# A change to a kernel

A Trainium2 kernel in raw Bass. Each change is traced through the code before it is run; then its result is given, and at the end why.

## The inputs

From the reference program:

~~~python
kernel_name = 'mk_xattn_ffn_d1_seqx_r4_92d52c'
~~~

The reference program's inputs, by name, type and shape:

~~~text
x: float32 [16, 256, 512]
ctx_2048: float32 [16, 256, 512]
L0_ffn_W1: float32 [2048, 512]
L0_ffn_W2: float32 [512, 2048]
~~~

## The kernel

This version passes the check below. Parts that the changes do not touch are left out, as marked.

~~~python
import concourse.bass as bass
from concourse import mybir
from contextlib import ExitStack
B, S, D = 16, 256, 512
HEADS = 8
DH = S // HEADS
F = 2048
P = 128
TILES = B * S // P
TH = P // DH
NC = D // P
UNITS = NC * TH
FC = F // D
FG = F // P
RING = 4
LOOPS = (TILES - 5) // RING
STACK = 16 * 3
EPS = 1e-5
OFFSET = 1536.0
MAGIC = 1.5 * 2.0 ** 23 + 0x6600
LEVELS = 127.0
SCALE = DH ** -0.5
Q_UP = 2.0
K_UP = 32.0
PLAN = dict(
    key_squares=[-35],
    stats_x=[-34],
    aggregate=[-33],
    all_reduce=[-33],
    rstd=[-31],
    xn=[-29],
    key_scale=[-30],
    kh=[-28],
    qh=[-29],
    kl=[-27],
    ql=[-27],
    maxima=[-21, -20, -19, -18, -17, -16, -15, -14, -13, -12, -11, -10, -9, -8, -7, -6],
    vt=[-7],
    vt_evac=[-7],
    cparts=[-6],
    ct=[-4],
    ct_evac=[-5],
    values=[6, 10, 15, 18],
    sums=[6, 7, 8, 9, 14, 15, 16, 17],
    denominators=[12, 19],
# ... lines 46 to 52 left out
    xn2=[25],
# ... lines 54 to 56 left out
    xqt=[29],
    xqt_evac=[28],
    first=[30, 31, 33, 33],
# ... lines 60 to 63 left out
    hidden_quantise=[35, 36],
    ht=[37, 39],
    ht_evac=[36, 39],
    second=[38, 39, 40, 41],
# ... lines 68 to 82 left out
)
WEIGHTS = dict(
    abs=[-18, -17, -16, -15, -2, -2, 2, 4],
    ones=[-20],
    sum=[-12, 5],
    quantise=[-12, -11, -9, -9, 7, 9, 11, 15],
    groups=[-10, -9, -7, -7, -6, -5, -4, -3, 9, 10, 12, 13, 15, 16, 18, 19],
)
ORDER = {'pool': ['key_rsqrt', 'xn', 'quantise', 'hidden_quantise', 'residual', 'ql', 'finish', 'rstd2', 'rstd',
          'xn2', 'all_reduce', 'sums'],
 'act': ['kh', 'vt_evac', 'tanh', 'ct_evac', 'qh', 'pv_evac', 'ht_evac', 'rescale', 'key_squares', 'xqt_evac',
         'quantise_act'],
 'dve': ['max_read', 'key_scale_b', 'cparts', 'norm2', 'cparts_low', 'aggregate', 'hidden_scale',
         'hidden_scale_b', 'attend', 'hidden_scale_c', 'norm2b', 'absmax2', 'invert_b', 'key_scale',
         'invert_c', 'invert', 'gate', 'hidden_max', 'moments2', 'hidden_scale_d', 'scale2', 'kl', 'scale2_b',
         'moments', 'stats_x'],
 'pe': ['xqt', 'maxima', 'ct', 'values', 'vt', 'first', 'ht', 'second', 'denominators']}
def due(u, step):
    return [(-(at // UNITS), (n,) if len(PLAN[step]) > 1 else ())
            for n, at in enumerate(PLAN[step]) if at % UNITS == u]
REDUCE_MAX = bass.bass_isa.ReduceOp.max
REDUCE_ADD = bass.bass_isa.ReduceOp.add
class Slot:
    def __init__(self, i, b, looped):
        self.i, self.b, self.looped = i, b, looped
    def has(self, off):
        return self.looped or 0 <= RING * self.i + self.b + off < TILES
    def at(self, per_tile, off, more):
        return self.i * (RING * per_tile) + (per_tile * (self.b + off) + more)
    def lap(self, off, each):
        assert not self.looped or self.b + off >= 0
        return self.i * each + each * ((self.b + off) // RING + 1)
    def ring(self, off):
        return (self.b + off) % RING
def wait(engine, sem, slot, per_tile, off, more):
    value = slot.at(per_tile, off, more)
    assert not slot.looped or per_tile * (slot.b + off) + more > 0
    if slot.looped or value > 0:
        engine.wait_ge(sem, value)
def wait_alone(engine, sem, slot, per_tile, off, more, passed):
    wait(engine, sem, slot, per_tile, off, more)
    if slot.looped:
        engine.sem_inc(passed, 1)
def build(nc, x, ctx_in, w1, w2, out):
    f32 = mybir.dt.float32
    f16 = mybir.dt.float16
    ALU = mybir.AluOpType
    ACT = mybir.ActivationFunctionType
    AX = mybir.AxisListType
# ... lines 132 to 138 left out
    with stack:
        def sb(name, shape, dt):
            return stack.enter_context(nc.sbuf_tensor(name, shape, dt))
        def pb(name, shape, dt):
            return stack.enter_context(nc.psum_tensor(name, shape, dt))
        def sem(name):
            return stack.enter_context(nc.semaphore(name))
# ... lines 146 to 151 left out
        kh = sb("kh", [P, 2, D], f16)
# ... lines 153 to 156 left out
        vt = sb("vt", [P, 2, NC, P], f32)
        probs = sb("probs", [P, NC, TH, D], f32)
# ... lines 159 to 163 left out
        xn2 = sb("xn2", [P, D], f32)
        xqt = sb("xqt", [P, NC, P], f16)
# ... lines 166 to 179 left out
        mv1 = sb("mv1", [P, RING, 2], f32)
        sm1 = sb("sm1", [P, RING, 8], f32)
        bn2 = sb("bn2", [P, RING, 6], f32)
        mv2 = sb("mv2", [P, RING, 2], f32)
        sm2 = sb("sm2", [P, RING, 8], f32)
        hmx = sb("hmx", [P, RING, FC], f32)
        sm3 = sb("sm3", [P, RING, 8], f32)
        wst = sb("wst", [P, 2, 12], f32)
        half = sb("half", [P, 1], f32)
        ones = sb("ones", [P, DH], f32)
        idf = sb("idf", [P, P], f32)
        idh = sb("idh", [P, P], f16)
        NEGMU, VEPS, RSTD, KSUM, KLONG, KCLAMP, INVK, ESC = range(8)
        AM, AMC, SQ, HZ = range(3, 7)
        HMAX, HS, HR, QS, FO = range(5)
        def low_half(ap):
            return ap.bitcast(f16).rearrange("p (c two) -> p c two", two=2)[:, :, 0]
        st = [pb(f"st{k}", [P, D], f32) for k in range(2)]
        mxp = [pb(f"mxp{k}", [P, D], f32) for k in range(2)]
        pv = pb("pv", [P, D], f32)
        dn = pb("dn", [P, D], f32)
        bank_a = pb("bank_a", [P, D], f32)
        bank_b = pb("bank_b", [P, D], f32)
        x_loaded = [sem(f"x_loaded{r}") for r in range(RING)]
        c_loaded = [sem(f"c_loaded{r}") for r in range(RING)]
        xr_loaded = [sem(f"xr_loaded{r}") for r in range(2)]
        k_stacked = [sem(f"k_stacked{r}") for r in range(RING)]
        q_stacked = [sem(f"q_stacked{r}") for r in range(RING)]
        c_stacked = [sem(f"c_stacked{r}") for r in range(RING)]
        y_stored = [sem(f"y_stored{r}") for r in range(2)]
        consts = sem("consts")
        consts0 = sem("consts0")
        passed = sem("passed")
        x_k_scales = sem("x_k_scales")
        (X_STATS, X_AGGREGATE, X_MEAN, X_VARIANCE, K_CLAMP, K_EXP, K_LOW) = range(1, 8)
        x_k_operands = sem("x_k_operands")
        (K_LONGEST, Q_RSTD, K_SCALE, Q_NORMED, Q_LOW) = range(1, 6)
        sq_done = sem("sq_done")
        kh_done = sem("kh_done")
        qh_done = sem("qh_done")
        mx_done = sem("mx_done")
        max_done = sem("max_done")
        cpart_done = sem("cpart_done")
        ct_done = sem("ct_done")
        ct_evac = sem("ct_evac")
        vt_done = sem("vt_done")
        vt_evac = sem("vt_evac")
        st_done = sem("st_done")
# ... lines 228 to 243 left out
        (_, _, _, H_PARTS, H_MAX, H_CLAMP, H_INVERTED, H_QUANTISE, H_OUT) = range(1, 10)
# ... lines 245 to 247 left out
        ht_evac = sem("ht_evac")
# ... lines 249 to 253 left out
        w_step = sem("w_step")
        WS = 12
        WG = 2 * NC
        w_sum = sem("w_sum")
        w_t = sem("w_t")
        w_evac = sem("w_evac")
        block = stack.enter_context(nc.Block())
        @block.sync
        def _(sp):
            def load(slot, off):
                r = slot.ring(off)
                wait_alone(sp, vt_evac, slot, 1, off - RING, 1, passed)
                t = slot.at(1, off, 0)
                sp.dma_start(xs[:, r, :], xi_t[t, :, :, :]).then_inc(x_loaded[r], 16)
                sp.dma_start(cs[:, r, :], ci_t[t, :, :, :]).then_inc(c_loaded[r], 16)
            def run(slot, loads=True, extra=None):
                if slot.has(2):
                    r, k = slot.ring(2), slot.ring(2) % 2
                    wait_alone(sp, st_done, slot, UNITS, 2 - RING, UNITS, passed)
                    wait(sp, x_k_scales, slot, K_LOW, 2, K_LOW)
                    for g, part in enumerate((kh, kl, kh)):
                        sp.dma_start(ks[DH * g:DH * (g + 1), r, :, :], part[:, k, :]).then_inc(k_stacked[r], 16)
                    wait(sp, x_k_operands, slot, Q_LOW, 2, Q_LOW)
                    for g, part in enumerate((qh, qh, ql)):
                        sp.dma_start(qs[DH * g:DH * (g + 1), r, :, :], part[:, k, :]).then_inc(q_stacked[r], 16)
                if slot.has(4) and loads:
                    load(slot, 4)
                if extra:
                    extra()
                if slot.has(0):
                    k = slot.ring(0) % 2
                    wait_alone(sp, tokens, slot, T_QUANTISED, -2, RESIDUAL, passed)
                    sp.dma_start(xr[:, k, :], x_t[slot.at(1, 0, 0), :, :]).then_inc(xr_loaded[k], 16)
                if slot.has(1):
                    r, k = slot.ring(1), slot.ring(1) % 2
                    wait(sp, ct_evac, slot, 1, 1, 1)
                    sp.dma_start(qs[3 * DH:3 * DH + 2, r, :, :].rearrange("o h m -> o (h m)"), crow[:, k, :]).then_inc(c_stacked[r], 16)
                if slot.has(-2):
                    wait_alone(sp, y_done, slot, 1, -2, 1, passed)
                    sp.dma_start(o_t[slot.at(1, -2, 0), :, :], ys[:, slot.ring(-2) % 2, :]).then_inc(y_stored[slot.ring(-2) % 2], 16)
            def load_weights(k, q):
                source = w1_v[:, NC * q:NC * (q + 1), :] if k == 0 else w2_v[:, q, :]
                sp.dma_start(wraw[k][:, q * F:(q + 1) * F], source).then_inc(w_loaded[k][q], 16)
# ... lines 297 to 312 left out
            for s in range(2 + RING * LOOPS, TILES + 2):
                run(Slot(LOOPS, s - RING * LOOPS, False))
            for r in range(2):
                sp.wait_ge(y_stored[r], 16 * (TILES // 2 + 1))
        def place(step, n):
            return FINE * PLAN[step][n] + FC * ORDER["pe"].index(step) + n
        FINE = FC * len(ORDER["pe"])
        def uses(*steps):
            return sorted((place(step, n), sem, per_tile, m) for step, n, sem, per_tile, m in steps)
        BANK_A = uses(("ht", 0, ht_evac, 2, 1), ("ht", 1, ht_evac, 2, 2), ("vt", 0, vt_evac, 1, 1),
                      ("ct", 0, ct_evac, 1, 1), ("xqt", 0, xqt_evac, 1, 1),
                      ("first", 1, gate_done, FC, 2), ("first", 3, gate_done, FC, 4))
        BANK_B = uses(("first", 0, gate_done, FC, 1), ("first", 2, gate_done, FC, 3), ("second", 0, y_scaled, 1, 1))
        def bank_free(engine, users, slot, off, at):
            before = []
            for at_user, done, per_tile, m in users:
                laps = (at - at_user - 1) // (FINE * UNITS)
                before.append((at_user + FINE * UNITS * laps, laps, done, per_tile, m))
            for back in range(3):
                for _, laps, done, per_tile, m in sorted(before, key=lambda x: -x[0]):
                    if slot.has(off + laps - back):
                        wait(engine, done, slot, per_tile, off + laps - back, m)
                        return
        @block.gpsimd
        def _(pool):
            pool.memset(idf[:, :], 0.0).then_inc(consts0, 1)
            pool.memset(idh[:, :], 0.0).then_inc(consts0, 1)
            pool.memset(ones[:, :], 1.0).then_inc(consts, 1)
            pool.memset(half[:, :], -0.5).then_inc(consts, 1)
            pool.wait_ge(consts0, 2)
            for m in (idf, idh):
                pool.affine_select(out=m[:, :], in_=m[:, :], compare_op=ALU.not_equal, fill=1.0,
                                   base=0, pattern=[[-1, P]], channel_multiplier=1).then_inc(consts, 1)
            pool.wait_ge(consts, 4)
            def all_reduce(slot, off):
                sm = sm1[:, slot.ring(off), :]
                wait_alone(pool, sq_done, slot, 1, off, 1, passed)
                pool.partition_all_reduce(sm[:, KLONG:KLONG + 1], sm[:, KSUM:KSUM + 1], P, REDUCE_MAX).then_inc(x_k_operands, 1)
            def rstd(slot, off):
                sm = sm1[:, slot.ring(off), :]
                wait_alone(pool, x_k_scales, slot, K_LOW, off, X_VARIANCE, passed)
                pool.tensor_tensor(sm[:, RSTD:RSTD + 1], sm[:, VEPS:VEPS + 1], half[:, :], ALU.pow).then_inc(x_k_operands, 1)
            def key_rsqrt(slot, off):
                sm = sm1[:, slot.ring(off), :]
                wait_alone(pool, x_k_scales, slot, K_LOW, off, K_CLAMP, passed)
                pool.tensor_tensor(sm[:, INVK:INVK + 1], sm[:, KCLAMP:KCLAMP + 1], half[:, :], ALU.pow).then_inc(x_k_operands, 1)
            def normalise(slot, off):
                r, k = slot.ring(off), slot.ring(off) % 2
                sm = sm1[:, r, :]
                wait_alone(pool, x_k_operands, slot, Q_LOW, off, Q_RSTD, passed)
                wait_alone(pool, qh_done, slot, 1, off - 2, 1, passed)
                pool.tensor_scalar(xn[:, k, :], xs[:, r, :], sm[:, NEGMU:NEGMU + 1], sm[:, RSTD:RSTD + 1],
                                   ALU.add, ALU.mult).then_inc(x_k_operands, 1)
            def query_low(slot, off):
                k = slot.ring(off) % 2
                wait_alone(pool, qh_done, slot, 1, off, 1, passed)
                if slot.has(off - 2):
                    pool.wait_ge(q_stacked[slot.ring(off - 2)], slot.lap(off - 2, STACK))
                pool.tensor_tensor(ql[:, k, :], xn[:, k, :], qh[:, k, :], ALU.subtract).then_inc(x_k_operands, 1)
            def pair_sum(slot, off, n):
                pair, h = divmod(n, TH)
                if h == 0:
                    wait_alone(pool, pv_done, slot, NC, off, 2 * pair + 1, passed)
                wait(pool, exp_done, slot, UNITS, off, TH * (2 * pair + 1) + h + 1)
                pool.tensor_tensor(probs[:, 2 * pair, h, :], probs[:, 2 * pair, h, :], probs[:, 2 * pair + 1, h, :],
                                   ALU.add).then_inc(sum_done, 1)
            def residual(slot, off):
                r = slot.ring(off)
                wait_alone(pool, token_scales, slot, T_HIDDEN, off, ATTENDED, passed)
                if not slot.looped and slot.b + off == 0:
                    pool.wait_ge(w_t, 2 * WG)
                pool.wait_ge(xr_loaded[r % 2], slot.i * 32 + 16 * ((slot.b + off) // 2 + 1))
                pool.tensor_tensor(x1[:, r, :], att[:, r % 2, :], xr[:, r % 2, :], ALU.add).then_inc(tokens, 1)
            def rstd2(slot, off):
                sm = sm2[:, slot.ring(off), :]
                wait(pool, token_scales, slot, T_HIDDEN, off, N_VARIANCE)
                pool.tensor_tensor(sm[:, RSTD:RSTD + 1], sm[:, VEPS:VEPS + 1], half[:, :], ALU.pow).then_inc(tokens, 1)
            def normalise2(slot, off):
                r = slot.ring(off)
                sm = sm2[:, r, :]
                wait_alone(pool, tokens, slot, T_QUANTISED, off, N_RSTD, passed)
                pool.tensor_scalar(xn2[:, :], x1[:, r, :], sm[:, NEGMU:NEGMU + 1], sm[:, RSTD:RSTD + 1],
                                   ALU.add, ALU.mult).then_inc(tokens, 1)
            def quantise(slot, off):
                r = slot.ring(off)
                wait_alone(pool, token_scales, slot, T_HIDDEN, off, T_SCALE, passed)
                pool.tensor_scalar(xqm[:, r % 2, :], xn2[:, :], sm2[:, r, SQ:SQ + 1], MAGIC, ALU.mult, ALU.add).then_inc(tokens, 1)
            def hidden_quantise(slot, off, n):
                if n == 0:
                    wait_alone(pool, hidden_scales, slot, H_OUT, off, H_QUANTISE, passed)
                part = hu[:, 2 * n * D:(2 * n + 1) * D]
                pool.tensor_scalar(part, part, sm3[:, slot.ring(off), QS:QS + 1], MAGIC,
                                   ALU.mult, ALU.add).then_inc(hq_done, 1)
            def finish(slot, off):
                r, k = slot.ring(off), slot.ring(off) % 2
                wait_alone(pool, y_scaled, slot, 1, off, 1, passed)
                pool.tensor_tensor(ys[:, k, :], ys[:, k, :], x1[:, r, :], ALU.add).then_inc(y_done, 1)
            def mean_sum(k):
                pool.wait_ge(w_step, WS * k + 1)
                pool.partition_all_reduce(wst[:, k, 5:6], wst[:, k, 4:5], P, REDUCE_ADD).then_inc(w_sum, 1)
            def ones_rows(k):
                pool.wait_ge(x_k_operands, Q_LOW)
                pool.memset(ks[3 * DH:P, :, :, :], -1.0).then_inc(consts, 1)
                pool.wait_ge(consts, 5)
            weights = ([(WEIGHTS["sum"][k], mean_sum, k) for k in range(2)] + [(WEIGHTS["ones"][0], ones_rows, 0)])
            def run(slot):
                steps = {"residual": residual, "rstd2": rstd2, "xn2": normalise2, "quantise": quantise,
                         "hidden_quantise": hidden_quantise, "all_reduce": all_reduce, "rstd": rstd,
                         "key_rsqrt": key_rsqrt, "xn": normalise, "ql": query_low, "finish": finish,
                         "sums": pair_sum}
                for u in range(UNITS):
                    for name in ORDER["pool"]:
                        for off, number in due(u, name):
                            if slot.has(off):
                                steps[name](slot, off, *number)
                    for at, step, *which in weights:
                        if not slot.looped and at == UNITS * slot.b + u:
                            step(*which)
# ... lines 431 to 438 left out
        def _(act):
            def exp(slot, u):
                c, h = divmod(u, TH)
                r = slot.ring(0)
                if u == 0:
                    wait(act, x_k_scales, slot, K_LOW, 0, K_EXP)
                if u == 0 and not slot.looped and slot.b == 0:
                    act.wait_ge(w_t, WG)
                if u % (2 * TH) == 0:
                    wait(act, dn_done, slot, 2, -1, c // 2 + 1)
                wait(act, st_done, slot, UNITS, 0, u + 1)
                act.activation(probs[:, c, h, :], st[u % 2][:, :], ACT.Exp, scale=sm1[:, r, ESC:ESC + 1]).then_inc(exp_done, 1)
            def values_evac(slot, off):
                wait(act, pv_done, slot, NC, off, NC)
                act.copy(pvs[:, slot.ring(off) % 2, :], pv[:, :]).then_inc(pv_evac, 1)
            def key_squares(slot, off):
                r = slot.ring(off)
                act.wait_ge(c_loaded[r], slot.lap(off, 16))
                wait(act, sq_done, slot, 1, off, 0)
                act.activation(squares[:, :], cs[:, r, :], ACT.Square, accum_out=sm1[:, r, KSUM:KSUM + 1]).then_inc(sq_done, 1)
            def key_high(slot, off):
                r, k = slot.ring(off), slot.ring(off) % 2
                if slot.has(off - 2):
                    act.wait_ge(k_stacked[slot.ring(off - 2)], slot.lap(off - 2, STACK))
                wait(act, x_k_operands, slot, Q_LOW, off, K_SCALE)
                act.activation(kh[:, k, :], cs[:, r, :], ACT.Copy, scale=sm1[:, r, INVK:INVK + 1]).then_inc(kh_done, 1)
            def query_high(slot, off):
                k = slot.ring(off) % 2
                if slot.has(off - 2):
                    act.wait_ge(q_stacked[slot.ring(off - 2)], slot.lap(off - 2, STACK))
                wait(act, x_k_operands, slot, Q_LOW, off, Q_NORMED)
                act.copy(qh[:, k, :], xn[:, k, :]).then_inc(qh_done, 1)
            def hidden_evac(slot, off, g):
                wait(act, ht_done, slot, 2, off, g + 1)
                act.activation(hqt[:, FG // 2 * g:FG // 2 * (g + 1), :], bank_a[:, :].bitcast(f16).rearrange("p (c t) -> p c t", t=P),
                               ACT.Copy, bias=-OFFSET).then_inc(ht_evac, 1)
            def hidden_quantise_act(slot, off, n):
                part = hu[:, (2 * n + 1) * D:(2 * n + 2) * D]
                wait(act, hidden_scales, slot, H_OUT, off, H_QUANTISE)
                act.activation(part, part, ACT.Copy, bias=MAGIC, scale=sm3[:, slot.ring(off), QS:QS + 1]).then_inc(hqa_done, 1)
            def values_t_evac(slot, off):
                wait(act, vt_done, slot, 1, off, 1)
                wait(act, pv_done, slot, NC, off - 2, NC)
                act.copy(vt[:, slot.ring(off) % 2, :, :], bank_a[:, :].rearrange("p (c t) -> p c t", t=P)).then_inc(vt_evac, 1)
            def maxima_evac(slot, off):
                wait(act, ct_done, slot, 1, off, 1)
                if slot.has(off - 2):
                    act.wait_ge(c_stacked[slot.ring(off - 2)], slot.lap(off - 2, 16))
                act.copy(crow[:, slot.ring(off) % 2, :], bank_a[0:2 * UNITS, 0:P // 2].bitcast(f16)).then_inc(ct_evac, 1)
            def tokens_evac(slot, off):
                wait(act, xqt_done, slot, 1, off, 1)
                act.activation(xqt[:, :, :], bank_a[:, 0:D // 2].bitcast(f16).rearrange("p (c t) -> p c t", t=P),
                               ACT.Copy, bias=-OFFSET).then_inc(xqt_evac, 1)
            def tanh(slot, off, fc):
                bank = (bank_b, bank_a)[fc % 2]
                wait(act, f1_done, slot, FC, off, fc + 1)
                wait(act, gate_done, slot, FC, off, fc - 1)
                if fc == 0:
                    wait(act, token_scales, slot, T_HIDDEN, off, T_HIDDEN)
                act.activation(th[:, fc % 2, :], bank[:, :], ACT.Tanh,
                               scale=sm2[:, slot.ring(off), HZ:HZ + 1]).then_inc(tanh_done, 1)
            def rescale(slot, off):
                r, k = slot.ring(off), slot.ring(off) % 2
                wait(act, f2_done, slot, FC, off, FC)
                wait(act, hidden_scales, slot, H_OUT, off, H_OUT)
                act.wait_ge(y_stored[k], slot.i * 32 + 16 * ((slot.b + off) // 2 + 1))
                act.activation(ys[:, k, :], bank_b[:, :], ACT.Copy, scale=sm3[:, r, FO:FO + 1]).then_inc(y_scaled, 1)
            def weights_abs(k, q):
                act.wait_ge(w_loaded[k][q], 16)
                if q + k:
                    act.wait_ge(w_abs, NC * k + q)
                act.activation(w2t[:, 0:NC, :], wraw[k][:, q * F:(q + 1) * F].rearrange("p (c d) -> p c d", d=D), ACT.Abs,
                               accum_out=wst[:, k, q:q + 1]).then_inc(w_abs, 1)
            def weights_evac(k, n):
# ... lines 513 to 516 left out
                else:
                    q, g = divmod(n, 2)
                    source = bank_b[:, :].bitcast(f16).rearrange("p (b t) -> p b t", t=P)
                    dst = w2t[:, g * WG:(g + 1) * WG, q * P:(q + 1) * P]
                act.activation(dst, source, ACT.Copy, bias=-OFFSET).then_inc(w_evac, 1)
            weights = ([(WEIGHTS["abs"][NC * k + q], weights_abs, k, q) for k in range(2) for q in range(NC)] +
                       [(WEIGHTS["groups"][WG * k + n], weights_evac, k, n) for k in range(2) for n in range(WG)])
            def run(slot):
                steps = {"pv_evac": values_evac, "ct_evac": maxima_evac, "key_squares": key_squares,
                         "kh": key_high, "qh": query_high, "ht_evac": hidden_evac, "vt_evac": values_t_evac,
                         "xqt_evac": tokens_evac, "tanh": tanh, "rescale": rescale,
                         "quantise_act": hidden_quantise_act}
                for u in range(UNITS):
                    if slot.has(0):
                        exp(slot, u)
                    for name in ORDER["act"]:
                        for off, number in due(u, name):
                            if slot.has(off):
                                steps[name](slot, off, *number)
                    for at, step, *which in weights:
                        if not slot.looped and at == UNITS * slot.b + u:
                            step(*which)
# ... lines 539 to 546 left out
        def _(dve):
            def stats_x(slot, off):
                r = slot.ring(off)
                dve.wait_ge(x_loaded[r], slot.lap(off, 16))
                dve.bn_stats(bn1[:, r, :], xs[:, r, :]).then_inc(x_k_scales, 1)
            def aggregate(slot, off):
                r = slot.ring(off)
                sm = sm1[:, r, :]
                wait_alone(dve, x_k_scales, slot, K_LOW, off, X_STATS, passed)
                dve.bn_aggr(mv1[:, r, :], bn1[:, r, :]).then_inc(x_k_scales, 1)
            def moments(slot, off):
                r = slot.ring(off)
                sm = sm1[:, r, :]
                wait(dve, x_k_scales, slot, K_LOW, off, X_AGGREGATE)
                dve.tensor_scalar(sm[:, NEGMU:NEGMU + 1], mv1[:, r, 0:1], -1.0, None, ALU.mult).then_inc(x_k_scales, 1)
                dve.tensor_scalar(sm[:, VEPS:VEPS + 1], mv1[:, r, 1:2], EPS, Q_UP ** -2, ALU.add, ALU.mult).then_inc(x_k_scales, 1)
            def key_scale(slot, off):
                sm = sm1[:, slot.ring(off), :]
                wait(dve, x_k_operands, slot, Q_LOW, off, K_LONGEST)
                dve.tensor_scalar(sm[:, KCLAMP:KCLAMP + 1], sm[:, KLONG:KLONG + 1], 1e-30, K_UP ** -2, ALU.max, ALU.mult).then_inc(x_k_scales, 1)
            def key_scale_b(slot, off):
                sm = sm1[:, slot.ring(off), :]
                wait(dve, x_k_scales, slot, K_LOW, off, K_CLAMP)
                wait(dve, x_k_operands, slot, Q_LOW, off, K_SCALE)
                dve.scalar_tensor_tensor(out=sm[:, ESC:ESC + 1], in0=sm[:, KCLAMP:KCLAMP + 1], scalar=SCALE / Q_UP, in1=sm[:, INVK:INVK + 1],
                                         op0=ALU.mult, op1=ALU.mult).then_inc(x_k_scales, 1)
            def key_low(slot, off):
                r, k = slot.ring(off), slot.ring(off) % 2
                wait(dve, kh_done, slot, 1, off, 1)
                dve.scalar_tensor_tensor(out=kl[:, k, :], in0=cs[:, r, :], scalar=sm1[:, r, INVK:INVK + 1],
                                         in1=kh[:, k, :], op0=ALU.mult, op1=ALU.subtract).then_inc(x_k_scales, 1)
            def maximum(slot, off, m):
                c, h = divmod(m, TH)
                wait(dve, mx_done, slot, UNITS, off, m + 1)
                dve.reduce_max(mx[:, slot.ring(off), NC * h + c:NC * h + c + 1], mxp[m % 2][:, :], axis=AX.X).then_inc(max_done, 1)
            def maximum_parts(slot, off):
                r = slot.ring(off)
                wait(dve, max_done, slot, UNITS, off, UNITS)
                dve.tensor_copy(cparts[:, r, 0, :], mx[:, r, :]).then_inc(cpart_done, 1)
            def maximum_low(slot, off):
                r = slot.ring(off)
                wait(dve, cpart_done, slot, 2, off, 1)
                dve.tensor_tensor(cparts[:, r, 1, :], mx[:, r, :], cparts[:, r, 0, :], ALU.subtract).then_inc(cpart_done, 1)
            def invert(slot, off):
                wait(dve, dn_done, slot, 2, off, 2)
                dve.transpose(dspread[:, :, :].rearrange("p a b -> p (a b)"), dn[:, :]).then_inc(token_scales, 1)
            def invert_b(slot, off):
                wait(dve, token_scales, slot, T_HIDDEN, off, D_SPREAD)
                dve.reciprocal(rspread[:, :], dspread[:, :, 0]).then_inc(token_scales, 1)
            def invert_c(slot, off):
                wait(dve, token_scales, slot, T_HIDDEN, off, D_INVERTED)
                dve.transpose(rden[:, :], rspread[:, :].unsqueeze(2).to_broadcast([P, D // DH, DH])).then_inc(token_scales, 1)
            def attend(slot, off):
                k = slot.ring(off) % 2
                wait(dve, pv_evac, slot, 1, off, 1)
                wait(dve, token_scales, slot, T_HIDDEN, off, D_BACK)
                dve.tensor_tensor(att[:, k, :], pvs[:, k, :], rden[:, :], ALU.mult).then_inc(token_scales, 1)
            def norm2(slot, off):
                r = slot.ring(off)
                wait(dve, tokens, slot, T_QUANTISED, off, RESIDUAL)
                dve.bn_stats(bn2[:, r, :], x1[:, r, :]).then_inc(token_scales, 1)
            def norm2b(slot, off):
                r = slot.ring(off)
                sm = sm2[:, r, :]
                wait_alone(dve, token_scales, slot, T_HIDDEN, off, N_STATS, passed)
                dve.bn_aggr(mv2[:, r, :], bn2[:, r, :]).then_inc(token_scales, 1)
            def moments2(slot, off):
                r = slot.ring(off)
                sm = sm2[:, r, :]
                wait(dve, token_scales, slot, T_HIDDEN, off, N_AGGREGATE)
                dve.tensor_scalar(sm[:, NEGMU:NEGMU + 1], mv2[:, r, 0:1], -1.0, None, ALU.mult).then_inc(token_scales, 1)
                dve.tensor_scalar(sm[:, VEPS:VEPS + 1], mv2[:, r, 1:2], EPS, None, ALU.add).then_inc(token_scales, 1)
            def absmax2(slot, off):
                sm = sm2[:, slot.ring(off), :]
                wait(dve, tokens, slot, T_QUANTISED, off, N_NORMED)
                dve.tensor_reduce(out=sm[:, AM:AM + 1], in_=xn2[:, :], axis=AX.X, op=ALU.max,
                                  apply_absolute_value=True).then_inc(token_scales, 1)
            def scale2(slot, off):
                sm = sm2[:, slot.ring(off), :]
                wait(dve, token_scales, slot, T_HIDDEN, off, T_MAX)
                dve.tensor_scalar(sm[:, AMC:AMC + 1], sm[:, AM:AM + 1], 1e-5, 1.0 / LEVELS, ALU.max, ALU.mult).then_inc(token_scales, 1)
            def scale2_b(slot, off):
                sm = sm2[:, slot.ring(off), :]
                wait(dve, token_scales, slot, T_HIDDEN, off, T_CLAMP)
                dve.reciprocal(sm[:, SQ:SQ + 1], sm[:, AMC:AMC + 1]).then_inc(token_scales, 1)
                dve.tensor_scalar(sm[:, HZ:HZ + 1], sm[:, AMC:AMC + 1], wst[:, 0, 8:9], None, ALU.mult).then_inc(token_scales, 1)
            def gate(slot, off, fc):
                bank = (bank_b, bank_a)[fc % 2]
                w = slice(fc * D, (fc + 1) * D)
                if fc == 0:
                    wait(dve, ht_done, slot, 2, off - 1, 2)
                wait(dve, tanh_done, slot, FC, off, fc + 1)
                dve.scalar_tensor_tensor(out=hu[:, w], in0=th[:, fc % 2, :], scalar=1.0, in1=bank[:, :],
                                         op0=ALU.add, op1=ALU.mult).then_inc(gate_done, 1)
            def hidden_max(slot, off, fc):
                wait(dve, gate_done, slot, FC, off, fc + 1)
                dve.tensor_reduce(out=hmx[:, slot.ring(off), fc:fc + 1], in_=hu[:, fc * D:(fc + 1) * D], axis=AX.X, op=ALU.max,
                                  apply_absolute_value=True).then_inc(hidden_scales, 1)
            def hidden_scale(slot, off):
                r = slot.ring(off)
                sm = sm3[:, r, :]
                wait(dve, hidden_scales, slot, H_OUT, off, H_PARTS)
                dve.tensor_reduce(out=sm[:, HMAX:HMAX + 1], in_=hmx[:, r, :], axis=AX.X, op=ALU.max).then_inc(hidden_scales, 1)
            def hidden_scale_b(slot, off):
                r = slot.ring(off)
                sm = sm3[:, r, :]
                hz = sm2[:, r, HZ:HZ + 1]
                wait(dve, hidden_scales, slot, H_OUT, off, H_MAX)
                dve.tensor_scalar(sm[:, HS:HS + 1], sm[:, HMAX:HMAX + 1], hz, 1e-5, ALU.mult, ALU.max).then_inc(hidden_scales, 1)
            def hidden_scale_c(slot, off):
                sm = sm3[:, slot.ring(off), :]
                wait(dve, hidden_scales, slot, H_OUT, off, H_CLAMP)
                dve.reciprocal(sm[:, HR:HR + 1], sm[:, HS:HS + 1]).then_inc(hidden_scales, 1)
            def hidden_scale_d(slot, off):
                r = slot.ring(off)
                sm = sm3[:, r, :]
                hz = sm2[:, r, HZ:HZ + 1]
                wait(dve, hidden_scales, slot, H_OUT, off, H_INVERTED)
                dve.tensor_scalar(sm[:, QS:QS + 1], sm[:, HR:HR + 1], LEVELS, hz, ALU.mult, ALU.mult).then_inc(hidden_scales, 1)
                dve.tensor_scalar(sm[:, FO:FO + 1], sm[:, HS:HS + 1], wst[:, 1, 8:9], None, ALU.mult).then_inc(hidden_scales, 1)
            def weights_scale(k):
                w = wst[:, k, :]
                dve.wait_ge(w_abs, NC * (k + 1))
                dve.tensor_reduce(out=w[:, 4:5], in_=w[:, 0:4], axis=AX.X, op=ALU.add).then_inc(w_step, 1)
                dve.wait_ge(w_sum, k + 1)
                dve.tensor_scalar(w[:, 6:7], w[:, 5:6], 1.0 / (F * D), 1e-5, ALU.mult, ALU.max).then_inc(w_step, 1)
                dve.wait_ge(w_step, WS * k + 2)
                dve.reciprocal(w[:, 7:8], w[:, 6:7]).then_inc(w_step, 1)
                dve.tensor_scalar(w[:, 8:9], w[:, 6:7], (0.5, 1.0 / LEVELS)[k], None, ALU.mult).then_inc(w_step, 1)
            def weights_quantise(k, q):
                part = wraw[k][:, q * F:(q + 1) * F]
                dve.wait_ge(w_step, WS * k + 4 + 2 * q)
                dve.tensor_scalar(part, part, wst[:, k, 7:8], 1.0, ALU.mult, ALU.min).then_inc(w_step, 1)
                dve.wait_ge(w_step, WS * k + 5 + 2 * q)
                dve.tensor_scalar(part, part, -1.0, MAGIC, ALU.max, ALU.add).then_inc(w_step, 1)
            weights = ([(WEIGHTS["sum"][k], weights_scale, k) for k in range(2)] +
                       [(WEIGHTS["quantise"][NC * k + q], weights_quantise, k, q) for k in range(2) for q in range(NC)])
            def run(slot):
                steps = {"max_read": maximum, "cparts": maximum_parts, "cparts_low": maximum_low,
                         "hidden_scale": hidden_scale, "hidden_scale_b": hidden_scale_b,
                         "hidden_scale_c": hidden_scale_c, "hidden_scale_d": hidden_scale_d, "norm2b": norm2b,
                         "moments2": moments2, "absmax2": absmax2, "scale2": scale2, "scale2_b": scale2_b,
                         "gate": gate, "invert": invert, "invert_b": invert_b, "invert_c": invert_c,
                         "attend": attend, "norm2": norm2, "hidden_max": hidden_max, "key_scale": key_scale,
                         "key_scale_b": key_scale_b, "kl": key_low, "stats_x": stats_x, "aggregate": aggregate,
                         "moments": moments}
                for u in range(UNITS):
                    for name in ORDER["dve"]:
                        for off, number in due(u, name):
                            if slot.has(off):
                                steps[name](slot, off, *number)
                    for at, step, *which in weights:
                        if not slot.looped and at == UNITS * slot.b + u:
                            step(*which)
# ... lines 701 to 708 left out
        def _(pe):
            pe.wait_ge(consts, 4)
            def scores(slot, u):
# ... lines 712 to 718 left out
                pe.matmul(st[u % 2][:, :], ks[0:3 * DH + 2, r, h, c * P:(c + 1) * P], qs[0:3 * DH + 2, r, h, :],
                          start=True, stop=True).then_inc(st_done, 1)
            def maxima(slot, off, m):
                c, h = divmod(m, TH)
                r = slot.ring(off)
                if m == 0:
                    pe.wait_ge(k_stacked[r], slot.lap(off, STACK))
                    pe.wait_ge(q_stacked[r], slot.lap(off, STACK))
                wait(pe, max_done, slot, UNITS, off, m - 1)
                pe.matmul(mxp[m % 2][:, :], qs[0:3 * DH, r, h, c * P:(c + 1) * P], ks[0:3 * DH, r, h, :],
                          start=True, stop=True).then_inc(mx_done, 1)
            def values(slot, off, c):
                k = slot.ring(off) % 2
                wait(pe, exp_done, slot, UNITS, off, TH * (c + 1))
                if c == 0:
                    wait(pe, vt_evac, slot, 1, off, 1)
                    wait(pe, pv_evac, slot, 1, off, 0)
                for h in range(TH):
                    last = pe.matmul(pv[DH * h:DH * (h + 1), :], vt[:, k, c, h:P:TH], probs[:, c, h, :],
                                     start=(c == 0), stop=(c == NC - 1), skip_group_check=True)
                last.then_inc(pv_done, 1)
            def denominators(slot, off, pair):
                wait(pe, sum_done, slot, 2 * TH, off, TH * (pair + 1))
                if pair == 0:
                    if not slot.looped and slot.b + off == 0:
                        pe.wait_ge(w_evac, WG)
                    wait(pe, token_scales, slot, T_HIDDEN, off - 1, D_SPREAD)
                for h in range(TH):
                    last = pe.matmul(dn[DH * h:DH * (h + 1), :], ones[:, :], probs[:, 2 * pair, h, :],
                                     start=(pair == 0), stop=(pair == 1), skip_group_check=True)
                last.then_inc(dn_done, 1)
            def hidden_transpose(slot, off, g):
                wait(pe, hq_done, slot, 2, off, g + 1)
                wait(pe, hqa_done, slot, 2, off, g + 1)
                bank_free(pe, BANK_A, slot, off, place("ht", g))
                for j in range(FG // 2):
                    f = FG // 2 * g + j
                    last = pe.transpose(bank_a[:, :].bitcast(f16)[:, j * P:(j + 1) * P],
                                        low_half(hu[:, f * P:(f + 1) * P]), idh[:, :])
                last.then_inc(ht_done, 1)
            def second(slot, off, g):
                wait(pe, ht_evac, slot, 2, off, g // 2 + 1)
                if g == 0:
                    bank_free(pe, BANK_B, slot, off, place("second", 0))
                for j in range(NC):
                    f = NC * g + j
                    last = pe.matmul(bank_b[:, :], hqt[:, f, :], w2t[:, f, :], start=(f == 0), stop=(f == FG - 1))
                last.then_inc(f2_done, 1)
            def values_transpose(slot, off):
                r = slot.ring(off)
                pe.wait_ge(c_loaded[r], slot.lap(off, 16))
                bank_free(pe, BANK_A, slot, off, place("vt", 0))
                for j in range(NC):
                    last = pe.transpose(bank_a[:, j * P:(j + 1) * P], cs[:, r, j * P:(j + 1) * P], idf[:, :])
                last.then_inc(vt_done, 1)
            def maxima_transpose(slot, off):
                wait(pe, cpart_done, slot, 2, off, 2)
                bank_free(pe, BANK_A, slot, off, place("ct", 0))
                pe.transpose(bank_a[0:2 * UNITS, 0:P // 2].bitcast(f16), cparts[:, slot.ring(off), :, :].rearrange("p a b -> p (a b)"),
                             idh[:, :]).then_inc(ct_done, 1)
            def tokens_transpose(slot, off):
                wait(pe, tokens, slot, T_QUANTISED, off, T_QUANTISED)
                bank_free(pe, BANK_A, slot, off, place("xqt", 0))
                for j in range(NC):
                    last = pe.transpose(bank_a[:, 0:D // 2].bitcast(f16)[:, j * P:(j + 1) * P],
                                        low_half(xqm[:, slot.ring(off) % 2, j * P:(j + 1) * P]), idh[:, :])
                last.then_inc(xqt_done, 1)
            def first(slot, off, fc):
                bank, users = ((bank_b, BANK_B), (bank_a, BANK_A))[fc % 2]
                if fc == 0:
                    if not slot.looped and slot.b + off == 0:
                        pe.wait_ge(w_evac, 2 * WG)
                    wait(pe, xqt_evac, slot, 1, off, 1)
                bank_free(pe, users, slot, off, place("first", fc))
                for j in range(NC):
                    last = pe.matmul(bank[:, :], xqt[:, j, :], w1t[:, j, fc * D:(fc + 1) * D], start=(j == 0), stop=(j == NC - 1))
                last.then_inc(f1_done, 1)
            def weights_transpose(k, n):
                q, g = divmod(n, 2)
                bank = (bank_b, (dn, bank_b)[k])[n % 2]
                if g == 0:
                    pe.wait_ge(w_step, WS * k + 6 + 2 * q)
                if k == 1:
                    pe.wait_ge(w_evac, WG + n)
                elif n >= 2:
                    pe.wait_ge(w_evac, n - 1)
                for j in range(2 * NC):
                    at = (2 * n + j // NC) * D + j % NC * P if k == 0 else q * F + (WG * g + j) * P
                    last = pe.transpose(bank[:, :].bitcast(f16)[:, j * P:(j + 1) * P], low_half(wraw[k][:, at:at + P]), idh[:, :])
                last.then_inc(w_t, 1)
            weights = [(WEIGHTS["groups"][WG * k + n], weights_transpose, k, n) for k in range(2) for n in range(WG)]
            def run(slot):
                steps = {"maxima": maxima, "values": values, "denominators": denominators,
                         "ct": maxima_transpose, "ht": hidden_transpose, "second": second,
                         "vt": values_transpose, "xqt": tokens_transpose, "first": first}
                for u in range(UNITS):
                    if slot.has(0):
                        scores(slot, u)
                    for name in ORDER["pe"]:
                        for off, number in due(u, name):
                            if slot.has(off):
                                steps[name](slot, off, *number)
                    for at, step, *which in weights:
                        if not slot.looped and at == UNITS * slot.b + u:
                            step(*which)
# ... lines 824 to 830 left out
def kernel(x, ctx_2048, L0_ffn_W1, L0_ffn_W2):
# ... lines 832 to 836 left out
    for name, a in (("x", x), ("ctx", ctx_2048), ("w1", L0_ffn_W1), ("w2", L0_ffn_W2)):
        arrays[name] = np.ascontiguousarray(a)
        args.append(nc.dram_tensor(name, a.shape, mybir.dt.from_np(arrays[name].dtype), kind="ExternalInput").ap())
    args.append(nc.dram_tensor("out", x.shape, mybir.dt.float32, kind="ExternalOutput").ap())
# ... lines 841 to 843 left out
~~~

## The check

Each version is built for the chip and then run in the instruction-level simulator with its race detector on. The run must end, and the outputs must be finite and agree with the reference within bounds. A version can fail by a data race, a semaphore race, a deadlock, NaN or inf, wrong values, a read of memory that it has not written, or a refusal by the build. The simulator fills memory that was never written with NaN and refuses most reads of bytes that still belong to an earlier tile.

## Change 1, to the kernel above

~~~diff
--- before.py
+++ after.py
@@ -21,15 +21,15 @@
 LEVELS = 127.0
 SCALE = DH ** -0.5
 Q_UP = 2.0
-K_UP = 32.0
+K_UP = 2.0 ** 13
 PLAN = dict(
-    key_squares=[-35],
+    key_squares=[-47],
+    key_norm=[-45],
     stats_x=[-34],
     aggregate=[-33],
-    all_reduce=[-33],
     rstd=[-31],
     xn=[-29],
-    key_scale=[-30],
+    key_scale=[-44],
     kh=[-28],
     qh=[-29],
     kl=[-27],
@@ -89,19 +89,17 @@
     groups=[-10, -9, -7, -7, -6, -5, -4, -3, 9, 10, 12, 13, 15, 16, 18, 19],
 )
 ORDER = {'pool': ['key_rsqrt', 'xn', 'quantise', 'hidden_quantise', 'residual', 'ql', 'finish', 'rstd2', 'rstd',
-          'xn2', 'all_reduce', 'sums'],
+          'xn2', 'sums'],
  'act': ['kh', 'vt_evac', 'tanh', 'ct_evac', 'qh', 'pv_evac', 'ht_evac', 'rescale', 'key_squares', 'xqt_evac',
          'quantise_act'],
  'dve': ['max_read', 'key_scale_b', 'cparts', 'norm2', 'cparts_low', 'aggregate', 'hidden_scale',
          'hidden_scale_b', 'attend', 'hidden_scale_c', 'norm2b', 'absmax2', 'invert_b', 'key_scale',
          'invert_c', 'invert', 'gate', 'hidden_max', 'moments2', 'hidden_scale_d', 'scale2', 'kl', 'scale2_b',
          'moments', 'stats_x'],
- 'pe': ['xqt', 'maxima', 'ct', 'values', 'vt', 'first', 'ht', 'second', 'denominators']}
+ 'pe': ['xqt', 'key_norm', 'maxima', 'ct', 'values', 'vt', 'first', 'ht', 'second', 'denominators']}
 def due(u, step):
     return [(-(at // UNITS), (n,) if len(PLAN[step]) > 1 else ())
             for n, at in enumerate(PLAN[step]) if at % UNITS == u]
-REDUCE_MAX = bass.bass_isa.ReduceOp.max
-REDUCE_ADD = bass.bass_isa.ReduceOp.add
 class Slot:
     def __init__(self, i, b, looped):
         self.i, self.b, self.looped = i, b, looped
@@ -186,10 +184,10 @@
         sm3 = sb("sm3", [P, RING, 8], f32)
         wst = sb("wst", [P, 2, 12], f32)
         half = sb("half", [P, 1], f32)
-        ones = sb("ones", [P, DH], f32)
+        ones = sb("ones", [P, P], f32)
         idf = sb("idf", [P, P], f32)
         idh = sb("idh", [P, P], f16)
-        NEGMU, VEPS, RSTD, KSUM, KLONG, KCLAMP, INVK, ESC = range(8)
+        NEGMU, VEPS, RSTD, KSUM, _, KCLAMP, INVK, ESC = range(8)
         AM, AMC, SQ, HZ = range(3, 7)
         HMAX, HS, HR, QS, FO = range(5)
         def low_half(ap):
@@ -211,10 +209,11 @@
         consts0 = sem("consts0")
         passed = sem("passed")
         x_k_scales = sem("x_k_scales")
-        (X_STATS, X_AGGREGATE, X_MEAN, X_VARIANCE, K_CLAMP, K_EXP, K_LOW) = range(1, 8)
+        (K_CLAMP, X_STATS, X_AGGREGATE, X_MEAN, X_VARIANCE, K_EXP, K_LOW) = range(1, 8)
         x_k_operands = sem("x_k_operands")
-        (K_LONGEST, Q_RSTD, K_SCALE, Q_NORMED, Q_LOW) = range(1, 6)
+        (Q_RSTD, K_SCALE, Q_NORMED, Q_LOW) = range(1, 5)
         sq_done = sem("sq_done")
+        norm_done = sem("norm_done")
         kh_done = sem("kh_done")
         qh_done = sem("qh_done")
         mx_done = sem("mx_done")
@@ -319,7 +318,7 @@
         FINE = FC * len(ORDER["pe"])
         def uses(*steps):
             return sorted((place(step, n), sem, per_tile, m) for step, n, sem, per_tile, m in steps)
-        BANK_A = uses(("ht", 0, ht_evac, 2, 1), ("ht", 1, ht_evac, 2, 2), ("vt", 0, vt_evac, 1, 1),
+        BANK_A = uses(("key_norm", 0, x_k_scales, K_LOW, K_CLAMP), ("ht", 0, ht_evac, 2, 1), ("ht", 1, ht_evac, 2, 2), ("vt", 0, vt_evac, 1, 1),
                       ("ct", 0, ct_evac, 1, 1), ("xqt", 0, xqt_evac, 1, 1),
                       ("first", 1, gate_done, FC, 2), ("first", 3, gate_done, FC, 4))
         BANK_B = uses(("first", 0, gate_done, FC, 1), ("first", 2, gate_done, FC, 3), ("second", 0, y_scaled, 1, 1))
@@ -344,10 +343,6 @@
                 pool.affine_select(out=m[:, :], in_=m[:, :], compare_op=ALU.not_equal, fill=1.0,
                                    base=0, pattern=[[-1, P]], channel_multiplier=1).then_inc(consts, 1)
             pool.wait_ge(consts, 4)
-            def all_reduce(slot, off):
-                sm = sm1[:, slot.ring(off), :]
-                wait_alone(pool, sq_done, slot, 1, off, 1, passed)
-                pool.partition_all_reduce(sm[:, KLONG:KLONG + 1], sm[:, KSUM:KSUM + 1], P, REDUCE_MAX).then_inc(x_k_operands, 1)
             def rstd(slot, off):
                 sm = sm1[:, slot.ring(off), :]
                 wait_alone(pool, x_k_scales, slot, K_LOW, off, X_VARIANCE, passed)
@@ -407,17 +402,14 @@
                 r, k = slot.ring(off), slot.ring(off) % 2
                 wait_alone(pool, y_scaled, slot, 1, off, 1, passed)
                 pool.tensor_tensor(ys[:, k, :], ys[:, k, :], x1[:, r, :], ALU.add).then_inc(y_done, 1)
-            def mean_sum(k):
-                pool.wait_ge(w_step, WS * k + 1)
-                pool.partition_all_reduce(wst[:, k, 5:6], wst[:, k, 4:5], P, REDUCE_ADD).then_inc(w_sum, 1)
             def ones_rows(k):
                 pool.wait_ge(x_k_operands, Q_LOW)
                 pool.memset(ks[3 * DH:P, :, :, :], -1.0).then_inc(consts, 1)
                 pool.wait_ge(consts, 5)
-            weights = ([(WEIGHTS["sum"][k], mean_sum, k) for k in range(2)] + [(WEIGHTS["ones"][0], ones_rows, 0)])
+            weights = [(WEIGHTS["ones"][0], ones_rows, 0)]
             def run(slot):
                 steps = {"residual": residual, "rstd2": rstd2, "xn2": normalise2, "quantise": quantise,
-                         "hidden_quantise": hidden_quantise, "all_reduce": all_reduce, "rstd": rstd,
+                         "hidden_quantise": hidden_quantise, "rstd": rstd,
                          "key_rsqrt": key_rsqrt, "xn": normalise, "ql": query_low, "finish": finish,
                          "sums": pair_sum}
                 for u in range(UNITS):
@@ -562,8 +554,8 @@
                 dve.tensor_scalar(sm[:, VEPS:VEPS + 1], mv1[:, r, 1:2], EPS, Q_UP ** -2, ALU.add, ALU.mult).then_inc(x_k_scales, 1)
             def key_scale(slot, off):
                 sm = sm1[:, slot.ring(off), :]
-                wait(dve, x_k_operands, slot, Q_LOW, off, K_LONGEST)
-                dve.tensor_scalar(sm[:, KCLAMP:KCLAMP + 1], sm[:, KLONG:KLONG + 1], 1e-30, K_UP ** -2, ALU.max, ALU.mult).then_inc(x_k_scales, 1)
+                wait(dve, norm_done, slot, 1, off, 1)
+                dve.tensor_scalar(sm[:, KCLAMP:KCLAMP + 1], bank_a[:, 0:1], 1e-30, K_UP ** -2, ALU.max, ALU.mult).then_inc(x_k_scales, 1)
             def key_scale_b(slot, off):
                 sm = sm1[:, slot.ring(off), :]
                 wait(dve, x_k_scales, slot, K_LOW, off, K_CLAMP)
@@ -669,7 +661,7 @@
                 dve.wait_ge(w_abs, NC * (k + 1))
                 dve.tensor_reduce(out=w[:, 4:5], in_=w[:, 0:4], axis=AX.X, op=ALU.add).then_inc(w_step, 1)
                 dve.wait_ge(w_sum, k + 1)
-                dve.tensor_scalar(w[:, 6:7], w[:, 5:6], 1.0 / (F * D), 1e-5, ALU.mult, ALU.max).then_inc(w_step, 1)
+                dve.tensor_scalar(w[:, 6:7], bank_b[:, 0:1], 1.0 / (F * D), 1e-5, ALU.mult, ALU.max).then_inc(w_step, 1)
                 dve.wait_ge(w_step, WS * k + 2)
                 dve.reciprocal(w[:, 7:8], w[:, 6:7]).then_inc(w_step, 1)
                 dve.tensor_scalar(w[:, 8:9], w[:, 6:7], (0.5, 1.0 / LEVELS)[k], None, ALU.mult).then_inc(w_step, 1)
@@ -744,7 +736,7 @@
                         pe.wait_ge(w_evac, WG)
                     wait(pe, token_scales, slot, T_HIDDEN, off - 1, D_SPREAD)
                 for h in range(TH):
-                    last = pe.matmul(dn[DH * h:DH * (h + 1), :], ones[:, :], probs[:, 2 * pair, h, :],
+                    last = pe.matmul(dn[DH * h:DH * (h + 1), :], ones[:, 0:DH], probs[:, 2 * pair, h, :],
                                      start=(pair == 0), stop=(pair == 1), skip_group_check=True)
                 last.then_inc(dn_done, 1)
             def hidden_transpose(slot, off, g):
@@ -771,6 +763,10 @@
                 for j in range(NC):
                     last = pe.transpose(bank_a[:, j * P:(j + 1) * P], cs[:, r, j * P:(j + 1) * P], idf[:, :])
                 last.then_inc(vt_done, 1)
+            def key_norm(slot, off):
+                wait(pe, sq_done, slot, 1, off, 1)
+                bank_free(pe, BANK_A, slot, off, place("key_norm", 0))
+                pe.matmul(bank_a[:, 0:1], ones[:, :], sm1[:, slot.ring(off), KSUM:KSUM + 1], start=True, stop=True).then_inc(norm_done, 1)
             def maxima_transpose(slot, off):
                 wait(pe, cpart_done, slot, 2, off, 2)
                 bank_free(pe, BANK_A, slot, off, place("ct", 0))
@@ -793,6 +789,11 @@
                 for j in range(NC):
                     last = pe.matmul(bank[:, :], xqt[:, j, :], w1t[:, j, fc * D:(fc + 1) * D], start=(j == 0), stop=(j == NC - 1))
                 last.then_inc(f1_done, 1)
+            def weights_sum(k):
+                pe.wait_ge(w_step, WS * k + 1)
+                if k == 1:
+                    pe.wait_ge(w_evac, WG)
+                pe.matmul(bank_b[:, 0:1], ones[:, :], wst[:, k, 4:5], start=True, stop=True).then_inc(w_sum, 1)
             def weights_transpose(k, n):
                 q, g = divmod(n, 2)
                 bank = (bank_b, (dn, bank_b)[k])[n % 2]
@@ -806,10 +807,11 @@
                     at = (2 * n + j // NC) * D + j % NC * P if k == 0 else q * F + (WG * g + j) * P
                     last = pe.transpose(bank[:, :].bitcast(f16)[:, j * P:(j + 1) * P], low_half(wraw[k][:, at:at + P]), idh[:, :])
                 last.then_inc(w_t, 1)
-            weights = [(WEIGHTS["groups"][WG * k + n], weights_transpose, k, n) for k in range(2) for n in range(WG)]
+            weights = ([(WEIGHTS["sum"][k], weights_sum, k) for k in range(2)] +
+                       [(WEIGHTS["groups"][WG * k + n], weights_transpose, k, n) for k in range(2) for n in range(WG)])
             def run(slot):
                 steps = {"maxima": maxima, "values": values, "denominators": denominators,
-                         "ct": maxima_transpose, "ht": hidden_transpose, "second": second,
+                         "key_norm": key_norm, "ct": maxima_transpose, "ht": hidden_transpose, "second": second,
                          "vt": values_transpose, "xqt": tokens_transpose, "first": first}
                 for u in range(UNITS):
                     if slot.has(0):
~~~

### Trace

1. The diff in order.
 - K_UP goes from 32 to 8192. key_squares moves from -35 to -47, key_norm is added at -45, key_scale moves from -30 to -44, and all_reduce goes.
 - ORDER loses all_reduce and gains a PE entry, so FINE grows from 4·9 to 4·10. The REDUCE names go.
 - `ones` grows from [128,64] to [128,128], and column KLONG goes.
 - x_k_scales is renumbered with K_CLAMP=1, X_STATS=2, X_AGGREGATE=3, X_MEAN=4, X_VARIANCE=5, K_EXP=6, K_LOW=7. x_k_operands drops to 4 per tile. norm_done is new.
 - BANK_A gains key_norm, released by x_k_scales K_CLAMP.
 - Pool all_reduce and mean_sum are removed.
 - DVE key_scale reads `bank_a[:, 0:1]`, and weights_scale reads `bank_b[:, 0:1]`.
 - The denominators matmul uses `ones[:, 0:DH]`. PE gains key_norm and weights_sum.

2. Arithmetic of the new scale. NC=4, TH=2, UNITS=8, TILES=32, LOOPS=27//4=6. The matmul of a 128×128 block of ones with KSUM gives every partition the sum of all squares instead of the maximum. INVK is K_UP/norm and ESC is norm/K_UP times SCALE/Q_UP, so the factor cancels. For roughly unit-variance data the norm is near 256 and INVK near 32, so f16 keys stay in the hundreds and the maxima in the thousands. No f16 overflow follows for such data, and the subtraction still uses the true row maxima. Closed.

3. Operand legality. `pe.matmul(bank_a[:, 0:1], ones[:, :], sm1[..KSUM..], start=True, stop=True)` contracts 128 partitions into one fp32 PSUM column of one bank. DVE reads one fp32 PSUM operand, which the Trainium skill's PSUM page permits. `ones` is written by the Pool memset and covered by `pe.wait_ge(consts, 4)`. KSUM is written by ScalarE, and `wait(pe, sq_done, slot, 1, off, 1)` covers it. The growth of `ones` is 256 bytes per partition. Legal.

4. The weight sum. weights_sum(0) waits w_step 1 and writes bank_b. weights_scale waits w_sum 1 before it reads. For k=1, w_step 13 and w_evac 8 are awaited. On PE, "sum" precedes "groups" in the list, at -12 against -10, and transposes wait w_step 6, which follows the read. For k=1 the sum sits at unit 5 and the first user of bank_b on tile 0 waits for `w_evac, 2 * WG`. Ordered.

5. x_k_operands after renumbering. rstd at -31 gives 1. key_rsqrt's PLAN entry is left out. xn is at -29 and ql at -27. The four stay within one 8-unit period if key_rsqrt lies between rstd and xn. No contradiction in the printed lines.

6. x_k_scales. Question: does a wait value 7·t+m still mean tile t's m-th step? That needs every increment of tile t to come before tile t+1's first. Before the change the run was stats -34 to kl -27, exactly one period, with the next stats at -26. Now tile t's clamp is at 8t-44:
 - clamp0 at -44 gives count 1.
 - clamp1 at -36 gives count 2.
 - stats0 at -34 gives count 3.
 - aggregate0 at -33 gives count 4.
 - clamp2 at -28.
 - kl0 at -27.
 - stats1 at -26.
 Clamp1 comes before stats0, so the numbering no longer holds. `wait_alone(dve, x_k_scales, ..., X_STATS, ...)` asks for 2, which clamp1 already supplied, so it does not wait for bn_stats. Likewise rstd on Pool asks for 5, which is reached when NEGMU is written, while VEPS is the next instruction. Those are possible data races if execution gets that far.

7. The same count in bank_free. Key_norm of tile 2 is at 16-45=-29. All BANK_A users of other steps in the preceding lap belong to negative tiles: vt at -7 shifted by five laps is -47, so for tile 2 it is tile -3. The first user that exists is key_norm of tile 1, one lap back, so PE waits x_k_scales ≥ 7·1+1 = 8. DVE increments that can precede clamp2 at -28 are clamp0, clamp1, and tile 0's stats, aggregate, two moments and K_EXP, seven at most. kl0 at -27 and stats1 at -26 come later in program order. clamp2 waits `norm_done` 3, which needs PE key_norm of tile 2. PE waits for 8, DVE holds at 7 or less, and each waits for the other for ever.

8. The input ring, independent of step 7. key_squares at -47 gives off = -(-47//8) = 6, u = 1. It waits `c_loaded[r], slot.lap(off, 16)`. SP loads cs with `wait_alone(sp, vt_evac, slot, 1, off - RING, 1, passed)`, so tile t's load needs vt_evac of tile t-4.
 - ScalarE reaches squares of tile t at 8t-47, and vt_evac of tile t-4 at 8(t-4)-7 = 8t-39. At the old -35 this order was right.
 - Tile 4: squares at slot -2, u=1 wait c_loaded[0] ≥ 32. SP needs vt_evac ≥ 1. That evacuation is at slot -1, u=1 on the same ScalarE queue, behind the blocked instruction. The Trainium skill's PSUM page states that ScalarE's queue is strict FIFO, so nothing passes it.
 - The later loop trips have the same geometry, for example tile 12 at unit 49 against tile 8's evacuation at unit 57.
 A second certain cycle.

9. Prologue start. Off 6 puts tile 0's squares in slot -6, where the old plan began in slot -5. The lines that give the first slot are left out, and the diff does not touch them. If they start at -5, tile 0 is skipped and tile 1's squares wait `sq_done` ≥ 1 with no increment to come, again a hang, and before stats0 is reached. This stays conditional.

10. Weighing. The cycles of steps 7 and 8 follow on every schedule from the printed plan and waits. The weakened waits of step 6 sit earlier in time and could be reported first as a data race if the prologue starts at slot -6, so B is the rival. With a prologue from slot -5, the hang comes before them. The forecast is that the version stops with engines waiting on each other.

Verdict before the run: it deadlocks (chance of passing: 3 in 100).

### Result

The version failed with a data race.

~~~text
RaceCondition: Single-core race (core 0)
WRITE(kh) without proper synchronization with prior op READ(kh) that updates k_stacked0 to 16, but this WRITE only waited on k_stacked0 >= 0. The prior op is SDMA packets on HWDGE queue of SP (qSPDynamicHW) engines 0,1,2,3,4,5,6,7,8,9,10,11,12,13,14,15 (#8 on engine 0).
Prior Instruction I-63 :  SP DMACopy wait:S[x_k_scales]>=7 out=[dt.float16@ks_set:[[8192, 32], [512, 4], [1, 512]]] in=[dt.float16@kh_set:[[1024, 128], [1, 1], [1, 512]]] queue=qSPDynamicHW mode=Copy oob_is_err=True cce_op=AluOpType.bypass single_packet=False ant_dge_precooked=False  update:S[k_stacked0]+=16
Current Instruction I-1154 : ACT Activation wait:S[x_k_operands]>=2 out=[dt.float16@kh_set:[[1024, 128], [1, 512]]] in=[dt.float32@cs_set:[[2048, 128], [1, 512]], 0, dt.float32@sm1_set+6:[[32, 128], [1, 1]], 0] func=ActivationFunctionType.Copy  update:S[kh_done]++1
~~~

## Trying a fix

Step 6 found it, though UNITS is 16 (DH 32, TH 4): clamp1 lands at -28, before kl0 at -27, likely as increment seven. I-63's x_k_scales>=7 then passes without kl0, unordered against I-1154, tile 0's kh write on x_k_operands>=2. A separate DVE clamp semaphore restores contiguous numbering within each tile.

~~~diff
--- before.py
+++ after.py
@@ -210,9 +210,10 @@
         passed = sem("passed")
         x_k_scales = sem("x_k_scales")
-        (K_CLAMP, X_STATS, X_AGGREGATE, X_MEAN, X_VARIANCE, K_EXP, K_LOW) = range(1, 8)
+        (X_STATS, X_AGGREGATE, X_MEAN, X_VARIANCE, K_EXP, K_LOW) = range(1, 7)
         x_k_operands = sem("x_k_operands")
         (Q_RSTD, K_SCALE, Q_NORMED, Q_LOW) = range(1, 5)
         sq_done = sem("sq_done")
         norm_done = sem("norm_done")
+        key_clamped = sem("key_clamped")
         kh_done = sem("kh_done")
         qh_done = sem("qh_done")
@@ -319,5 +320,5 @@
         def uses(*steps):
             return sorted((place(step, n), sem, per_tile, m) for step, n, sem, per_tile, m in steps)
-        BANK_A = uses(("key_norm", 0, x_k_scales, K_LOW, K_CLAMP), ("ht", 0, ht_evac, 2, 1), ("ht", 1, ht_evac, 2, 2), ("vt", 0, vt_evac, 1, 1),
+        BANK_A = uses(("key_norm", 0, key_clamped, 1, 1), ("ht", 0, ht_evac, 2, 1), ("ht", 1, ht_evac, 2, 2), ("vt", 0, vt_evac, 1, 1),
                       ("ct", 0, ct_evac, 1, 1), ("xqt", 0, xqt_evac, 1, 1),
                       ("first", 1, gate_done, FC, 2), ("first", 3, gate_done, FC, 4))
@@ -350,5 +351,5 @@
             def key_rsqrt(slot, off):
                 sm = sm1[:, slot.ring(off), :]
-                wait_alone(pool, x_k_scales, slot, K_LOW, off, K_CLAMP, passed)
+                wait_alone(pool, key_clamped, slot, 1, off, 1, passed)
                 pool.tensor_tensor(sm[:, INVK:INVK + 1], sm[:, KCLAMP:KCLAMP + 1], half[:, :], ALU.pow).then_inc(x_k_operands, 1)
             def normalise(slot, off):
@@ -556,8 +557,8 @@
                 sm = sm1[:, slot.ring(off), :]
                 wait(dve, norm_done, slot, 1, off, 1)
-                dve.tensor_scalar(sm[:, KCLAMP:KCLAMP + 1], bank_a[:, 0:1], 1e-30, K_UP ** -2, ALU.max, ALU.mult).then_inc(x_k_scales, 1)
+                dve.tensor_scalar(sm[:, KCLAMP:KCLAMP + 1], bank_a[:, 0:1], 1e-30, K_UP ** -2, ALU.max, ALU.mult).then_inc(key_clamped, 1)
             def key_scale_b(slot, off):
                 sm = sm1[:, slot.ring(off), :]
-                wait(dve, x_k_scales, slot, K_LOW, off, K_CLAMP)
+                wait(dve, key_clamped, slot, 1, off, 1)
                 wait(dve, x_k_operands, slot, Q_LOW, off, K_SCALE)
                 dve.scalar_tensor_tensor(out=sm[:, ESC:ESC + 1], in0=sm[:, KCLAMP:KCLAMP + 1], scalar=SCALE / Q_UP, in1=sm[:, INVK:INVK + 1],
~~~

The six remaining x_k_scales steps run from -34 to -27, before the next tile's -18, so SP's K_LOW wait again includes kl. Clamps count one per tile, on DVE alone. With UNITS at 16, the cycles of steps 7 and 8 vanish. The new risk is a hidden cycle: key_norm waits for the fourth gate, whose place is left out and must precede unit 35. One extra semaphore is likely to fit. Chance of passing: 77 in 100.

The patched version passed the check.

The pass shows that taking the clamps out of the shared count is enough, not that it is the only cure; it does not settle whether clamp1 or K_EXP was seventh. The patch cures the fault, was not run on a chip, keeps the early plan, and costs one semaphore. "must precede unit 35" guessed at left-out gate and max_read lines; the printed waits and ORDER require the fourth gate at unit 35 or earlier, since `key_scale` comes before `gate` at 36. That K_EXP and the moments lie inside -34 to -27 also rests on left-out lines.

## Why change 1 failed

A wait for a count proves a step only if no schedule can reach the count before that step's increment; the code's per-tile arithmetic relies on this. Before the change all seven increments of a tile likely lay between -34 and -27 (some places are left out), inside one period, so SP's wait also proved kl. A chip could be harmed too (not run): nothing makes the DMA wait for kh or kl, so stale keys could be copied.

The trace in hindsight. Step 1 already has `ones` start as [128,64], though `[P, DH]` is [128,32]. Step 2 then spread the same error: "NC=4, TH=2, UNITS=8". DH was taken as 64, though `DH = S // HEADS` is 32; the sixteen `maxima` entries and eight `sums` entries show UNITS=16 and TH=4.

Step 6 had the right idea, a shared count out of order, but its numbers are false: stats 1 is at -18, not -26, and clamp 1 at -28 is after stats 0 at -34, so tile 0's wait for 2 still means what it says, and likely so does its wait for 5 (the PLAN entry of `moments`, which makes that increment, is left out). The wait it never counted is SP's for K_LOW.

Step 7's hang is false: key_norm 2 is at -13, after kl 0 and stats 1. Step 8's is false: squares of tile t are at 16t-47, after the evacuation of tile t-4 at 16t-71; the patched version keeps that plan and passes. Step 9 falls as well, since -47 and -35 both give off 3. Step 5's period is 16. Step 3's growth of `ones` is 384 bytes per partition. Step 10 is false where it rests on steps 7 and 8, which turned the forecast to a deadlock.

To carry over. When a step on a shared per-tile counter is moved, derive the period from the constants, list the increments of all tiles whose steps may overlap in issue order, and recheck every wait, the last step's included.
